# A change to a kernel

A Trainium2 kernel in raw Bass. Each change is traced through the code before it is run; then its result is given, and at the end why.

## The inputs

From the reference program:

~~~python
kernel_name = 'mk_seq_postln_d1_jaxref_r8_812c93'
~~~

The reference program's inputs, by name, type and shape:

~~~text
L0_attn_hidden_states: float32 [4, 256, 256]
L0_attn_W_in: float32 [10304, 256]
L0_attn_conv_w: float32 [6144, 4]
L0_attn_conv_b: float32 [6144]
L0_attn_dt_bias: float32 [64]
L0_attn_A_log: float32 [64]
L0_attn_D: float32 [64]
L0_attn_norm_weight: float32 [4096]
L0_attn_W_out: float32 [256, 4096]
L0_ffn_sim_matrix: float32 [256, 32]
L0_ffn_gates: float32 [32]
L0_ffn_w_q: float32 [32, 64, 256]
L0_ffn_w_k: float32 [32, 64, 256]
L0_ffn_w_v: float32 [32, 64, 256]
L0_ffn_o_weights: float32 [32, 64, 256]
~~~

## The kernel

This version passes the check below. Parts that the changes do not touch are left out, as marked.

~~~python
from contextlib import ExitStack
import concourse.bass as bass
from concourse import mybir
F32 = mybir.dt.float32
F32R = mybir.dt.float32r
BF16 = mybir.dt.bfloat16
ALU = mybir.AluOpType
ACT = mybir.ActivationFunctionType
AX_X = mybir.AxisListType.X
P = 128
BATCH, SEQ, DM = 4, 256, 256
TOK = BATCH * SEQ
NTT = TOK // P
KT = DM // P
HEADS, HD, NSTATE, GROUPS = 64, 64, 128, 8
HG = HEADS // GROUPS
PAIRS = HG // 2
GCH = HG * HD
XT = GCH // P
CONV_T = XT + 2
NT = CONV_T + XT
TAPS = 4
BLK = 3 * P
NPART = 3
HALF = TOK // 2
EPS = 1e-5
EXPERTS, EH = 32, 64
QUART = 4
EHQ = EH // QUART
TOPK = EXPERTS // 2
NEG = -3.4028234663852886e38
CONV_U = 2 * CONV_T
GATE_U = 2 * XT
UNITS = CONV_U + GATE_U
QS = BATCH * PAIRS
BESIDE = [
    [("x0", 1), ("u", 0)], [("x1", 1)], [("s", 1), ("u", 1)], [("u", 2)],
    [("x0", 2)], [("x1", 2), ("u", 3)], [("s", 2), ("u", 4)], [("u", 5), ("q", 0)],
    [("x0", 3)], [("x1", 3), ("u", 6)], [("s", 3)], [("oa", 0), ("ob", 0), ("u", 7)],
    [("u", 8), ("q", 1)], [("oa", 1), ("ob", 1), ("u", 9)], [], [("q", 2), ("oa", 2)],
]
Y_BUF = [0, 1, 2, 0]
SPLIT_T = 5
SHIFTS = 4
BIG = 1e30
MISC = ([("x0", 0), ("x1", 0), ("s", 0)]
        + [use for step in BESIDE for use in step if use[0] not in ("u", "ob")] + [("q", 3), ("oa", 3)])
MISCS = len(MISC)
MISC_AT = {use: i for i, use in enumerate(MISC)}
DT_STEPS, CS_STEPS, LN2 = 3, 29, 47
LN1, V_SEQ, V_NORM, V_EXP, V_ROUTE = 18, 27, 28, 45, 49
CONSTS = 14
def kernel_body(nc, xT, x_rows, w_in, w_dt, conv_wb, dt_bias, a_log, d_norm,
                          w_out, sim, gates, w_v, w_o, out):
    with ExitStack() as ctx:
        def sb(name, shape, dt=F32):
            return ctx.enter_context(nc.sbuf_tensor(name, shape, dt))
        def sem(name):
            return ctx.enter_context(nc.semaphore(name))
        cs_l_dram = nc.dram_tensor("cs_l_dram", (BATCH, NPART, HEADS, BLK), BF16, kind="Internal").ap()
        cs_s_dram = nc.dram_tensor("cs_s_dram", (BATCH, NPART, HEADS, SEQ), BF16, kind="Internal").ap()
        x_hi = sb("x_hi", [P, KT, TOK], F32R)
        x_lo = sb("x_lo", [P, KT, TOK], F32R)
        w_raw = sb("w_raw", [P, 4096])
        w_hi = sb("w_hi", [P, NT, KT, P], F32R)
        w_lo = sb("w_lo", [P, NT, KT, P], F32R)
        conv = [sb(f"conv{k}", [P, CONV_T * TOK]) for k in range(2)]
        gate = sb("gate", [P, XT * TOK])
        xdt = [sb(f"xdt{k}", [P, 2, GCH]) for k in range(2)]
        cs_l = [sb(f"cs_l{k}", [2 * NPART, HG, BLK], BF16) for k in range(2)]
        cs_s = [sb(f"cs_s{k}", [2 * NPART, HG, SEQ], BF16) for k in range(2)]
        mix = [sb(f"mix{k}", [P, 2, BLK]) for k in range(2)]
        score = [sb(f"score{k}", [P, BLK]) for k in range(2)]
        y = [sb(f"y{k}", [P, XT, SEQ]) for k in range(3)]
        shifted = [sb(f"shifted{k}", [P, HALF]) for k in range(SHIFTS)]
        squares = sb("squares", [P, XT, SEQ])
        sq_half = sb("sq_half", [P, 2, SEQ])
        sq_sum = sb("sq_sum", [P, SEQ])
        wo_raw = sb("wo_raw", [P, XT, DM])
        wo_nw = sb("wo_nw", [P, XT, DM])
        acc = sb("acc", [P, NTT, DM])
        dt_tok = sb("dt_tok", [P, NTT, HEADS])
        ident = sb("ident", [P, P])
        ident_b = sb("ident_b", [P, P], BF16)
        above = sb("above", [P, P], BF16)
        ones = sb("ones", [P, P])
        taps_of = [sb(f"taps{k}", [P, CONV_T, TAPS + 1]) for k in range(2)]
        dnw = [sb(f"dnw{k}", [P, 2, XT]) for k in range(2)]
        dtb = sb("dtb", [HEADS, 1])
        alog = sb("alog", [HEADS, 1])
# ... lines 91 to 108 left out
        mean_w = sb("mean_w", [P, 1])
        def head_rows(t, k, w=TOK):
            return t[0:HEADS, k * TOK:k * TOK + w]
        sp_abs, dt_T, abar, cs1, rest = (head_rows(conv[1], k) for k in range(5))
# ... lines 113 to 122 left out
        NB = EHQ * QUART * BATCH
# ... lines 124 to 128 left out
        def bank(name):
            return ctx.enter_context(nc.psum_tensor(name, [P, 512], F32))
        proj = [bank("proj0"), bank("proj1")]
        lmat = ctx.enter_context(nc.psum_tensor("lmat", [P, 2, 512], F32))
# ... lines 133 to 153 left out
        pool_step = sem("pool_step")
# ... lines 155 to 157 left out
        conv_done = sem("conv_done")
        gate_done = sem("gate_done")
        silu_done = sem("silu_done")
# ... lines 161 to 169 left out
        sqsum_done = sem("sqsum_done")
# ... lines 171 to 181 left out
        def misc_no(g, kind, b):
            return g * MISCS + MISC_AT[(kind, b)]
        def misc_bank(kind, b):
            return misc[MISC_AT[(kind, b)] % 2]
        def unit_bank(u):
            return lmat[:, u - 2 * SPLIT_T, :] if 2 * SPLIT_T <= u < CONV_U else proj[u % 2][:, :]
        def conv_tile(k, j):
            return conv[k][:, j * TOK:(j + 1) * TOK]
        block = ctx.enter_context(nc.Block())
        @block.sync
        def _(sp):
# ... lines 193 to 212 left out
            def load_cs(g, b):
                h = slice(HG * g, HG * g + HG) if isinstance(g, int) else bass.ds(HG * g, HG)
                sp.dma_start(cs_l[b % 2][0:NPART, :, :], cs_l_dram[b, :, h, :]).then_inc(cs_loaded[b % 2], 16)
                sp.dma_start(cs_s[b % 2][NPART:2 * NPART, :, :], cs_s_dram[b, :, h, :]) \
                    .then_inc(cs_loaded[b % 2], 16)
            load_cs(0, 0)
            load_cs(0, 1)
            def step(g, k, weights, next_group):
                def turn_cs(b):
                    if b < 2 or next_group:
                        sp.wait_ge(l_ready, QS * g + PAIRS * (b + 1))
                        if b < 2:
                            load_cs(g, b + 2)
                        else:
                            load_cs(g + 1, b - 2)
                turn_cs(0)
                if weights:
                    sp.wait_ge(conv_done, CONV_U * (g + 1))
                    sp.dma_start(taps_of[k][:, :, :], conv_wb[g + 2]).then_inc(taps_loaded[k], 16)
                    sp.wait_ge(w_lo_done, 2 * g + 4)
                    sp.dma_start(w_raw[:, 0:NT * KT * P], w_in[g + 2]).then_inc(w_loaded, 16)
                if next_group:
                    sp.wait_ge(gated, 1 + BATCH * g)
                    sp.dma_start(dnw[1 - k][:, :, :], d_norm[g + 1]).then_inc(dnw_loaded[1 - k], 16)
                    sp.wait_ge(wo_scaled, g + 1)
                    sp.dma_start(wo_raw[:, :, :], w_out[g + 1]).then_inc(wo_loaded, 16)
                for b in range(1, BATCH):
                    turn_cs(b)
# ... lines 241 to 257 left out
        def _(pe):
            def unit(n, u):
                j, half = (u // 2, u % 2) if u < CONV_U else \
                    (CONV_T + (u - CONV_U) % XT, (u - CONV_U) // XT)
                if u == 0:
                    pe.wait_ge(w_lo_done, 2 * n + 1)
                if u == 2 * SPLIT_T:
                    pe.wait_ge(w_lo_done, 2 * n + 2)
                if u in (0, 1):
                    if not (isinstance(n, int) and n == 0):
                        pe.wait_ge(gate_done, GATE_U * n - 1 + u)
                elif u < 2 * SPLIT_T:
                    pe.wait_ge(mid_taps, CONV_U * n + u - 1)
                elif u < CONV_U:
                    if not (isinstance(n, int) and n == 0):
                        pe.wait_ge(mix_done, QS * n + 1)
                elif u < CONV_U + 2:
                    pe.wait_ge(mid_taps, CONV_U * n + u - CONV_U + 2 * SPLIT_T - 1)
                else:
                    pe.wait_ge(gate_done, GATE_U * n + u - CONV_U - 1)
                parts = [(w, x, k) for k in range(KT) for w, x in ((w_hi, x_hi), (w_hi, x_lo), (w_lo, x_hi))]
                for i, (w, x, k) in enumerate(parts):
                    mm = pe.matmul(unit_bank(u), lhsT=w[:, j, k, :],
                                   rhs=x[:, k, half * HALF:(half + 1) * HALF],
                                   start=(i == 0), stop=(i == len(parts) - 1))
                mm.then_inc(proj_ready, 1)
            def misc_wait(g, kind, b):
                pe.wait_ge(misc_free, misc_no(g, kind, b) + 1)
            def turn(g, k, b, c):
                if b == 0 and c == 0:
                    pe.wait_ge(silu_done, 3 * g + 3)
                misc_wait(g, f"x{c}", b)
                for j in range(XT):
                    mm = pe.transpose(misc_bank(f"x{c}", b)[:, j * P:(j + 1) * P],
                                      conv_tile(k, j)[:, b * SEQ + c * P:b * SEQ + (c + 1) * P], ident[:, :])
                mm.then_inc(misc_ready, 1)
            def scores(g, k, b):
                misc_wait(g, "s", b)
                bt, ct = conv_tile(k, XT), conv_tile(k, XT + 1)
                t0 = b * SEQ
                pe.matmul(misc_bank("s", b)[:, 0:SEQ], lhsT=bt[:, t0:t0 + P], rhs=ct[:, t0:t0 + SEQ],
                          start=True, stop=True)
                pe.matmul(misc_bank("s", b)[:, SEQ:BLK], lhsT=bt[:, t0 + P:t0 + SEQ],
                          rhs=ct[:, t0 + P:t0 + SEQ], start=True, stop=True).then_inc(misc_ready, 1)
            def differences(g, q):
                b, p = q // PAIRS, q % PAIRS
                if p == 0:
                    pe.wait_ge(cs_loaded[b % 2], 32 * (2 * g + b // 2 + 1))
                pe.wait_ge(mix_done, QS * g + q + 1)
                for i in range(2):
                    h = 2 * p + i
                    diag = lmat[:, i, 0:BLK].rearrange("p (c l) -> p c l", c=3)[:, 0:3:2, :]
                    pe.matmul(diag, lhsT=ident_b[:, :], rhs=above[:, :].unsqueeze(1).to_broadcast([P, 2, P]),
                              start=True, stop=False, skip_group_check=True)
                    pe.matmul(lmat[:, i, 0:SEQ], lhsT=cs_s[b % 2][:, h, 0:P], rhs=cs_l[b % 2][:, h, 0:SEQ],
                              start=False, stop=False, skip_group_check=True)
                    mm = pe.matmul(lmat[:, i, SEQ:BLK], lhsT=cs_s[b % 2][:, h, P:SEQ],
                                   rhs=cs_l[b % 2][:, h, SEQ:BLK], start=False, stop=True,
                                   skip_group_check=True)
                mm.then_inc(l_ready, 1)
            def mixed(g, q):
                b, p = q // PAIRS, q % PAIRS
                pe.wait_ge(mix_done, QS * g + q + 2)
                pe.wait_ge(y_free, QS * g + q + 1)
                yp = yps[q % 2]
                for i in range(2):
                    ch = slice((2 * p + i) * HD, (2 * p + i + 1) * HD)
                    pe.matmul(yp[i * HD:(i + 1) * HD, P:SEQ], lhsT=xdt[b % 2][:, 1, ch],
                              rhs=mix[q % 2][:, i, SEQ:BLK], start=True, stop=False,
                              skip_group_check=True)
                for i in range(2):
                    ch = slice((2 * p + i) * HD, (2 * p + i + 1) * HD)
                    mm = pe.matmul(yp[i * HD:(i + 1) * HD, 0:SEQ], lhsT=xdt[b % 2][:, 0, ch],
                                   rhs=mix[q % 2][:, i, 0:SEQ], start=False, stop=True,
                                   skip_group_check=True)
                mm.then_inc(y_ready, 1)
            def sum_squares(g, b):
                misc_wait(g, "q", b)
                pe.wait_ge(sqsum_done, BATCH * g + b + 1)
                for t in range(2):
                    mm = pe.matmul(misc_bank("q", b)[:, t:t + 1], lhsT=sq_sum[:, t * P:(t + 1) * P],
                                   rhs=ones[:, 0:1], start=True, stop=True)
                mm.then_inc(misc_ready, 1)
            def project_out(g, b, t):
                if t == 0:
                    misc_wait(g, "oa", b)
                    if b == 0:
                        pe.wait_ge(wo_scaled, g + 1)
                for j in range(XT):
                    mm = pe.matmul(misc_bank("oa", b)[:, t * DM:(t + 1) * DM],
                                   lhsT=y[Y_BUF[b]][:, j, t * P:(t + 1) * P], rhs=wo_nw[:, j, :],
                                   start=(j == 0), stop=(j == XT - 1))
                if t == 1:
                    mm.then_inc(misc_ready, 1)
            def open_group(g, k):
                turn(g, k, 0, 0)
                turn(g, k, 0, 1)
                scores(g, k, 0)
                differences(g, 0)
            def step(g, k, project):
                for q in range(QS):
                    if q >= 1:
                        differences(g, q)
                        mixed(g, q - 1)
                    for what, i in BESIDE[q]:
                        if what == "u":
                            if project:
                                unit(g + 1, i)
                        elif what in ("x0", "x1"):
                            turn(g, k, i, int(what[1]))
                        elif what == "s":
                            scores(g, k, i)
                        elif what == "q":
                            sum_squares(g, i)
                        else:
                            project_out(g, i, ("oa", "ob").index(what))
                def units(first, count):
                    if project:
                        for u in range(first, first + count):
                            unit(g + 1, u)
                project_out(g, BATCH - 2, 1)
                mixed(g, QS - 1)
                units(2 * SPLIT_T, 6)
                sum_squares(g, BATCH - 1)
                units(2 * SPLIT_T + 6, 1)
                project_out(g, BATCH - 1, 0)
                units(2 * SPLIT_T + 7, 1)
                project_out(g, BATCH - 1, 1)
                units(2 * SPLIT_T + 8, 2)
                if project:
                    open_group(g + 1, 1 - k)
            pe.wait_ge(x_lo_done, 1)
            pe.wait_ge(small_loaded, 16 * 5)
            for half in range(2):
                for k in range(KT):
                    mm = pe.matmul(proj[half][0:HEADS, :], lhsT=wdt[:, k, :],
                                   rhs=x_raw[:, k, half * HALF:(half + 1) * HALF],
                                   start=(k == 0), stop=(k == KT - 1))
                mm.then_inc(dt_ps, 1)
            pe.wait_ge(consts, CONSTS)
            pe.wait_ge(v_step, DT_STEPS)
            for t in range(NTT):
                mm = pe.transpose(misc[0][:, t * HEADS:(t + 1) * HEADS], dt_T[:, t * P:(t + 1) * P],
                                  ident[0:HEADS, 0:HEADS])
            mm.then_inc(dt_ps, 1)
            for u in range(UNITS):
                unit(0, u)
            open_group(0, 0)
            with pe.Fori(0, (GROUPS - 2) // 2) as i:
                step(2 * i, 0, True)
                step(2 * i + 1, 1, True)
            step(GROUPS - 2, 0, True)
            step(GROUPS - 1, 1, False)
            for t in range(NTT):
                pe.wait_ge(tail_v, LN1 + t)
                if t % 2 == 0 and t >= 4:
                    pe.wait_ge(tail_a, t // 2 - 1)
                for k in range(KT):
                    mm = pe.transpose(proj[(t // 2) % 2][:, k * SEQ + (t % 2) * P:k * SEQ + (t % 2 + 1) * P],
                                      acc[:, t, k * P:(k + 1) * P], ident[:, :])
                if t % 2 == 1:
                    mm.then_inc(tail_pe, 1)
            for k in range(KT):
                for b in range(BATCH):
                    for t in range(2):
                        mm = pe.matmul(yps[0][:, k * BATCH + b:k * BATCH + b + 1],
                                       lhsT=acc[:, 2 * b + t, k * P:(k + 1) * P], rhs=mean_w[:, :],
                                       start=(t == 0), stop=(t == 1))
            mm.then_inc(tail_pe, 1)
            pe.wait_ge(tail_v, V_SEQ)
            for k in range(KT):
# ... lines 429 to 433 left out
            for k in range(KT):
                mm = pe.matmul(yps[1][0:BATCH, 64:65], lhsT=seqsq[:, k, :], rhs=ones[:, 0:1],
                               start=(k == 0), stop=(k == KT - 1))
            mm.then_inc(tail_pe, 1)
            pe.wait_ge(tail_v, V_ROUTE)
            for w in range(2):
                mm = pe.matmul(yps[0][:, 16 + w * BATCH:16 + (w + 1) * BATCH],
                               lhsT=small[:, 12 + 4 * w:16 + 4 * w, :], rhs=ident[0:BATCH, 0:BATCH],
                               start=True, stop=True)
            mm.then_inc(tail_pe, 1)
            pe.wait_ge(tail_v, V_ROUTE + 2)
            pe.wait_ge(experts_loaded, 16 * 2 * QUART)
            for w, src, dst in ((0, wv_sb, misc[0]), (1, wo_sb, misc[1])):
                for k in range(KT):
                    for h in range(EHQ):
                        c0 = (k * EHQ + h) * QUART * BATCH
                        mm = pe.matmul(dst[:, c0:c0 + QUART * BATCH], lhsT=src[:, h, k * P:(k + 1) * P],
                                       rhs=route[:, w, :, :], start=True, stop=True)
                mm.then_inc(tail_pe, 1)
            for b in range(BATCH):
                if b == 0:
# ... lines 455 to 457 left out
                for k in range(KT):
                    mm = pe.matmul(proj[b % 2][0:EH, 0:SEQ], lhsT=wvT[:, k, :, b],
                                   rhs=x1T[:, k, b * SEQ:(b + 1) * SEQ], start=(k == 0), stop=(k == KT - 1))
                mm.then_inc(tail_pe, 1)
                if b == 1:
                    pe.wait_ge(tail_v, V_ROUTE + 3)
                    for bb in range(BATCH):
                        for k in range(KT):
                            mm = pe.transpose(lmat[0:EH, bb // 2, (bb % 2) * DM + k * P:(bb % 2) * DM + (k + 1) * P],
                                              woT[:, k, :, bb], ident[:, :])
                    mm.then_inc(wo_turned, 1)
            pe.wait_ge(tail_v, V_ROUTE + 4)
            for t in range(NTT):
# ... lines 471 to 477 left out
        def _(act):
            def split_hi(n, part):
                lo, hi = (0, SPLIT_T) if part == 0 else (SPLIT_T, NT)
                act.wait_ge(w_loaded, 16 * n + 16)
                if not (isinstance(n, int) and n == 0):
                    act.wait_ge(proj_ready, UNITS * n - (UNITS - 2 * SPLIT_T if part == 0 else 0))
                act.activation(w_hi[:, lo:hi, :, :].rearrange("p t k c -> p (t k c)"),
                               w_raw[:, lo * KT * P:hi * KT * P], ACT.Copy).then_inc(w_hi_done, 1)
            def first_tap(n, k, u, loads):
                j, half = u // 2, u % 2
                if u == 0 and not (isinstance(n, int) and n < 1):
                    act.wait_ge(gated, 1 + BATCH * (n - 1))
                if u == 0:
                    act.wait_ge(taps_loaded[k], 16 * (loads + 1))
                act.wait_ge(proj_ready, UNITS * n + u + 1)
                act.activation(conv_tile(k, j)[:, half * HALF:(half + 1) * HALF], unit_bank(u), ACT.Identity,
                               bias=taps_of[k][:, j, TAPS:TAPS + 1],
                               scale=taps_of[k][:, j, TAPS - 1:TAPS])
            def oldest_tap(n, k, u):
                if not (isinstance(n, int) and n == 0 and u < SHIFTS):
                    act.wait_ge(conv_done, CONV_U * n + u - SHIFTS + 1)
                j = u // 2
                src = unit_bank(u).rearrange("p (b t) -> p b t", t=SEQ)[:, :, 0:SEQ - TAPS + 1]
                dst = shifted[u % SHIFTS][:, :].rearrange("p (b t) -> p b t", t=SEQ)[:, :, TAPS - 1:SEQ]
                act.activation(dst, src, ACT.Identity, scale=taps_of[k][:, j, 0:1]).then_inc(old_tap, 1)
            def silu(n, k, i):
                act.wait_ge(conv_done, CONV_U * n + 4 * (i + 1))
                v = conv[k][:, 2 * i * TOK:2 * (i + 1) * TOK]
                act.activation(v, v, ACT.Silu).then_inc(silu_done, 1)
            def gate_unit(n, u):
                half, j = u // XT, u % XT
                if j == 0:
                    if not (isinstance(n, int) and n == 0):
                        act.wait_ge(gated, 1 + BATCH * (n - 1) + 2 * half + 2)
                    elif half == 0:
                        act.wait_ge(cs_stored, 2 * 16 * BATCH)
                act.wait_ge(proj_ready, UNITS * n + CONV_U + u + 1)
                act.activation(gate[:, j * TOK + half * HALF:j * TOK + (half + 1) * HALF],
                               proj[u % 2][:, :], ACT.Silu).then_inc(gate_done, 1)
            def silus_and_gates(n, k, last):
                if last is not None:
                    square(*last)
                gate_unit(n, 0)
                gate_unit(n, 1)
                silu(n, k, 0)
                gate_unit(n, 2)
                gate_unit(n, 3)
                silu(n, k, 1)
                gate_unit(n, 4)
                gate_unit(n, 5)
                silu(n, k, 2)
                gate_unit(n, 6)
                gate_unit(n, 7)
            def square(g, b):
                act.wait_ge(gated, 1 + BATCH * g + b + 1)
                act.activation(squares[:, :, :], y[Y_BUF[b]][:, :, :], ACT.Square).then_inc(sq_done, 1)
            def step(turn, k, project, split):
                g = 2 * turn + k
                def units_of(q):
                    return [u for what, u in BESIDE[q] if what == "u" and project]
                def first_taps(q):
                    for u in units_of(q):
                        first_tap(g + 1, 1 - k, u, turn + k)
                def oldest_taps(q):
                    for u in units_of(q):
                        oldest_tap(g + 1, 1 - k, u)
                for q in range(QS):
                    b, p = q // PAIRS, q % PAIRS
                    if q >= 1:
                        first_taps(q - 1)
                    act.wait_ge(l_ready, QS * g + q + 1)
                    act.activation(lmat[:, :, 0:BLK], lmat[:, :, 0:BLK], ACT.Exp, scale=-1.0).then_inc(exp_done, 1)
                    if q >= 1:
                        oldest_taps(q - 1)
                    if p == 2 and b >= 1:
                        square(g, b - 1)
                    if q == 5 and project:
                        split_hi(g + 1, 1)
                    if q == 15 and split:
                        split_hi(g + 2, 0)
                first_taps(QS - 1)
                oldest_taps(QS - 1)
                if project:
                    for u in range(2 * SPLIT_T, CONV_U):
                        first_tap(g + 1, 1 - k, u, turn + k)
                        oldest_tap(g + 1, 1 - k, u)
                    silus_and_gates(g + 1, 1 - k, (g, BATCH - 1))
                else:
                    square(g, BATCH - 1)
            act.wait_ge(x_loaded, 16)
            act.activation(x_hi[:, :, :], x_raw, ACT.Copy).then_inc(x_hi_done, 1)
            split_hi(0, 0)
            split_hi(0, 1)
            act.wait_ge(dt_ps, 2)
            act.wait_ge(small_loaded, 16 * 5)
            for half in range(2):
# ... lines 574 to 577 left out
            act.activation(sp_abs, sp_abs, ACT.Exp, scale=-1.0).then_inc(a_step, 1)
            act.activation(neg_a[:, :], alog[:, :], ACT.Exp).then_inc(a_step, 1)
            act.wait_ge(a_step, 4)
            act.activation(sp_abs, sp_abs, ACT.Ln, bias=1.0).then_inc(a_step, 1)
            act.activation(simsq[:, :, :], simw[:, :, :], ACT.Square).then_inc(a_step, 1)
            act.activation(sig[:, :], sig[:, :], ACT.Sigmoid).then_inc(a_step, 1)
            for u in range(CONV_U):
                first_tap(0, 0, u, 0)
                oldest_tap(0, 0, u)
            silus_and_gates(0, 0, None)
            split_hi(1, 0)
            with act.Fori(0, (GROUPS - 2) // 2) as i:
                step(i, 0, True, True)
                step(i, 1, True, True)
            step(GROUPS // 2 - 1, 0, True, False)
            step(GROUPS // 2 - 1, 1, False, False)
            for b in range(BATCH):
                act.wait_ge(tail_pe, b + 1)
                act.activation(x1T[:, :, b * SEQ:(b + 1) * SEQ],
# ... lines 597 to 606 left out
        def _(dve):
            steps = [0]
            def chain(ins):
                steps[0] += 1
                ins.then_inc(v_step, 1)
                dve.wait_ge(v_step, steps[0])
            def taps(n, k, u):
                j, half = u // 2, u % 2
                dve.wait_ge(old_tap, CONV_U * n + u + 1)
                src = unit_bank(u).rearrange("p (b t) -> p b t", t=SEQ)
                dst = conv_tile(k, j)[:, half * HALF:(half + 1) * HALF].rearrange("p (b t) -> p b t", t=SEQ)
                for s in range(1, TAPS - 1):
                    ins = dve.scalar_tensor_tensor(
                        out=dst[:, :, s:SEQ], in0=src[:, :, 0:SEQ - s], scalar=taps_of[k][:, j, TAPS - 1 - s:TAPS - s],
                        in1=dst[:, :, s:SEQ], op0=ALU.mult, op1=ALU.add)
                    if s < TAPS - 2:
                        ins.then_inc(tap_step, 1)
                        dve.wait_ge(tap_step, (TAPS - 3) * (CONV_U * n + u) + s)
                    else:
                        ins.then_inc(mid_taps, 1)
            def take_x(g, b, c):
                dve.wait_ge(misc_ready, misc_no(g, f"x{c}", b) + 1)
                src = misc_bank(f"x{c}", b)[:, :].rearrange("p (h c) -> p h c", h=HG)
                h0 = bass.ds(HG * g, HG) if not isinstance(g, int) else slice(HG * g, HG * g + HG)
                dts = dt_tok[:, 2 * b + c, h0].unsqueeze(2).to_broadcast([P, HG, HD])
                dve.tensor_tensor(xdt[b % 2][:, c, :].rearrange("p (h c) -> p h c", h=HG), src, dts,
                                  ALU.mult).then_inc(misc_free, 1)
            def take_score(g, b):
                dve.wait_ge(misc_ready, misc_no(g, "s", b) + 1)
                dve.tensor_copy(score[b % 2][:, :], misc_bank("s", b)[:, 0:BLK]).then_inc(misc_free, 1)
            def mixing(g, q):
                b = q // PAIRS
                if q % PAIRS == 0:
                    dve.wait_ge(misc_free, misc_no(g, "s", b) + 3)
                dve.wait_ge(exp_done, QS * g + q + 1)
                dve.tensor_tensor(mix[q % 2][:, :, :], lmat[:, :, 0:BLK],
                                  score[b % 2][:, :].unsqueeze(1).to_broadcast([P, 2, BLK]),
                                  ALU.mult).then_inc(mix_done, 1)
            def take_y(g, k, q):
                b, p = q // PAIRS, q % PAIRS
                dve.wait_ge(y_ready, QS * g + q + 1)
                ins = dve.scalar_tensor_tensor(
                    out=y[Y_BUF[b]][:, p, :], in0=conv_tile(k, p)[:, b * SEQ:(b + 1) * SEQ], scalar=dnw[k][:, 0, p:p + 1],
                    in1=yps[q % 2][:, 0:SEQ], op0=ALU.mult, op1=ALU.add)
                ins.then_inc(y_free, 1)
            def take_var(g, b):
                dve.wait_ge(misc_ready, misc_no(g, "q", b) + 1)
                dve.tensor_scalar(var[b % 2][:, :], misc_bank("q", b)[:, 0:2], 1.0 / GCH, EPS,
                                  ALU.mult, ALU.add).then_inc(misc_free, 1)
            def take_out(g, b):
                dve.wait_ge(misc_ready, misc_no(g, "oa", b) + 1)
                dve.wait_ge(rstd_done, BATCH * g + b + 1)
                dve.wait_ge(acc_done, BATCH * g + b + 1)
                for t in range(2):
                    a = acc[:, 2 * b + t, :]
                    ins = dve.scalar_tensor_tensor(out=a, in0=misc_bank("oa", b)[:, t * DM:(t + 1) * DM],
                                                   scalar=rstd[b % 2][:, t:t + 1], in1=a,
                                                   op0=ALU.mult, op1=ALU.add)
                    ins.then_inc(acc_done if t == 0 else misc_free, 1)
            def step(turn, k, project):
                g = 2 * turn + k
                dve.wait_ge(dnw_loaded[k], 16 * (turn + 1))
                def all_taps(q):
                    for what, u in BESIDE[q]:
                        if what == "u" and project:
                            taps(g + 1, 1 - k, u)
                def take(q):
                    for what, b in BESIDE[q]:
                        if what in ("x0", "x1"):
                            take_x(g, b, int(what[1]))
                        elif what == "s":
                            take_score(g, b)
                        elif what == "q":
                            take_var(g, b)
                        elif what == "ob":
                            take_out(g, b)
                for q in range(QS):
                    mixing(g, q)
                    if q >= 1:
                        take_y(g, k, q - 1)
                        take(q - 1)
                        all_taps(q - 1)
                all_taps(QS - 1)
                take(QS - 1)
                take_y(g, k, QS - 1)
                if project:
                    for u in range(2 * SPLIT_T, CONV_U):
                        taps(g + 1, 1 - k, u)
                take_out(g, BATCH - 2)
                take_var(g, BATCH - 1)
                take_out(g, BATCH - 1)
                if project:
                    open_group(g + 1)
            def open_group(g):
                take_x(g, 0, 0)
                take_x(g, 0, 1)
                take_score(g, 0)
# ... lines 704 to 711 left out
            for half in range(2):
                chain(dve.tensor_scalar(dt_T[:, half * HALF:(half + 1) * HALF], proj[half][0:HEADS, :],
                                        dtb[:, :], 0.0, ALU.add, ALU.max))
            dve.wait_ge(a_step, 5)
            chain(dve.tensor_tensor(dt_T, dt_T, sp_abs, ALU.add))
            chain(dve.tensor_scalar(abar, dt_T, neg_a[:, :], None, ALU.mult))
            dve.wait_ge(consts, CONSTS)
            for t in range(NTT):
                cols = slice(t * P, (t + 1) * P)
                chain(dve.tensor_tensor_scan(cs1[:, cols], ones[0:HEADS, :], abar[:, cols], 0.0,
                                             ALU.mult, ALU.add))
            for b in range(BATCH):
                e0 = b * SEQ + P - 1
# ... lines 725 to 756 left out
            def tail(ins, wait=True):
                tv[0] += 1
                ins.then_inc(tail_v, 1)
                if wait:
                    dve.wait_ge(tail_v, tv[0])
# ... lines 762 to 828 left out
            dve.wait_ge(v_step, steps[0])
            dve.tensor_scalar(lnv[:, :], bna[:, :, 1], EPS, None, ALU.add).then_inc(v_step, 1)
            steps[0] += 1
            assert steps[0] == LN2, steps[0]
# ... lines 833 to 837 left out
        def _(pool):
            def split_lo(n, part):
                lo, hi = (0, SPLIT_T) if part == 0 else (SPLIT_T, NT)
                pool.wait_ge(w_hi_done, 2 * n + 1 + part)
                pool.tensor_tensor(w_lo[:, lo:hi, :, :].rearrange("p t k c -> p (t k c)"),
                                   w_raw[:, lo * KT * P:hi * KT * P],
                                   w_hi[:, lo:hi, :, :].rearrange("p t k c -> p (t k c)").bitcast(F32),
                                   ALU.subtract).then_inc(w_lo_done, 1)
            def scale_out_weights(g, k, loads):
                pool.wait_ge(dnw_loaded[k], 16 * (loads + 1))
                pool.wait_ge(wo_loaded, 16 * g + 16)
                pool.tensor_tensor(wo_nw[:, :, :], wo_raw[:, :, :],
                                   dnw[k][:, 1, :].unsqueeze(2).to_broadcast([P, XT, DM]),
                                   ALU.mult).then_inc(wo_scaled, 1)
            def add_oldest(n, k, u):
                j, half = u // 2, u % 2
                pool.wait_ge(mid_taps, CONV_U * n + u + 1)
                dst = conv_tile(k, j)[:, half * HALF:(half + 1) * HALF] \
                    .rearrange("p (b t) -> p b t", t=SEQ)[:, :, TAPS - 1:SEQ]
                src = shifted[u % SHIFTS][:, :].rearrange("p (b t) -> p b t", t=SEQ)[:, :, TAPS - 1:SEQ]
                pool.tensor_tensor(dst, dst, src, ALU.add).then_inc(conv_done, 1)
            def gate_y(g, b):
                pool.wait_ge(y_free, QS * g + PAIRS * (b + 1) + 2)
                if b % 2 == 0:
                    pool.wait_ge(gate_done, GATE_U * g + XT * (b // 2 + 1))
                gv = gate[:, :].rearrange("p (j t) -> p j t", j=XT)[:, :, b * SEQ:(b + 1) * SEQ]
                pool.tensor_tensor(y[Y_BUF[b]][:, :, :], y[Y_BUF[b]][:, :, :], gv, ALU.mult).then_inc(gated, 1)
            def sum_tiles(g, b):
                pool.wait_ge(sq_done, BATCH * g + b + 1)
                pool.tensor_tensor(sq_half[:, :, :], squares[:, 0:2, :], squares[:, 2:4, :], ALU.add) \
                    .then_inc(pool_step, 1)
                pool.wait_ge(pool_step, BATCH * g + b + 1)
                pool.tensor_tensor(sq_sum[:, :], sq_half[:, 0, :], sq_half[:, 1, :], ALU.add).then_inc(sqsum_done, 1)
            def root(g, b):
                pool.wait_ge(misc_free, misc_no(g, "q", b) + 3)
                pool.tensor_tensor(rstd[b % 2][:, :], var[b % 2][:, :], mhalf[:, 0:2], ALU.pow) \
                    .then_inc(rstd_done, 1)
            def step(turn, k, split, next_group):
                g = 2 * turn + k
                split_rest = not (k == 1 and not next_group)
                def add_units(units):
                    if split_rest:
                        for u in units:
                            add_oldest(g + 1, 1 - k, u)
                for q in range(1, QS):
                    b = q // PAIRS - 1
                    if q in (9, 14):
                        root(g, b - 1)
                    if q % PAIRS == 0:
                        gate_y(g, b)
                    add_units([u for what, u in BESIDE[q - 1] if what == "u"])
                    if q >= PAIRS and q % PAIRS == 2:
                        sum_tiles(g, b)
                    if q == 7 and split_rest:
                        split_lo(g + 1, 1)
                gate_y(g, BATCH - 1)
                root(g, BATCH - 2)
                add_units(range(2 * SPLIT_T, CONV_U))
                sum_tiles(g, BATCH - 1)
                if split:
                    split_lo(g + 2, 0)
                root(g, BATCH - 1)
                if next_group:
                    pool.wait_ge(misc_ready, misc_no(g, "oa", BATCH - 1) + 1)
                    scale_out_weights(g + 1, 1 - k, turn + k)
            pool.memset(ident[:, :], 0.0).then_inc(consts, 1)
            pool.memset(above[:, :], BIG).then_inc(consts, 1)
            pool.memset(ones[:, :], 1.0).then_inc(consts, 1)
# ... lines 906 to 919 left out
            pool.tensor_tensor(x_lo[:, :, :], x_raw, x_hi[:, :, :].bitcast(F32), ALU.subtract) \
                .then_inc(x_lo_done, 1)
            split_lo(0, 0)
            split_lo(0, 1)
            pool.wait_ge(small_loaded, 16 * 5)
            scale_out_weights(0, 0, 0)
            pool.memset(small[:, :, :], 0.0).then_inc(gated, 1)
            for u in range(CONV_U):
                add_oldest(0, 0, u)
            split_lo(1, 0)
# ... lines 930 to 943 left out
def kernel(L0_attn_hidden_states, L0_attn_W_in, L0_attn_conv_w, L0_attn_conv_b, L0_attn_dt_bias, L0_attn_A_log,
# ... lines 945 to 953 left out
    def by_group(a, tiles):
        return a.reshape(GROUPS, tiles, P, *a.shape[1:])
# ... lines 956 to 961 left out
    arrays = {
# ... lines 963 to 972 left out
        "gates": np.tile(np.asarray(L0_ffn_gates).reshape(1, EXPERTS), (BATCH, 1)),
# ... lines 974 to 978 left out
    for name, a in arrays.items():
        arrays[name] = a = np.ascontiguousarray(a)
        args.append(nc.dram_tensor(name, a.shape, mybir.dt.from_np(a.dtype), kind="ExternalInput").ap())
    out = nc.dram_tensor("out", (BATCH, SEQ, DM), F32, kind="ExternalOutput").ap()
# ... lines 983 to 986 left out
~~~

## The check

Each version is built for the chip and then run in the instruction-level simulator with its race detector on. The run must end, and the outputs must be finite and agree with the reference within bounds. A version can fail by a data race, a semaphore race, a deadlock, NaN or inf, wrong values, a read of memory that it has not written, or a refusal by the build. The simulator fills memory that was never written with NaN and refuses most reads of bytes that still belong to an earlier tile.

## Change 1, to the kernel above

~~~diff
--- before.py
+++ after.py
@@ -34,17 +34,17 @@
 UNITS = CONV_U + GATE_U
 QS = BATCH * PAIRS
 BESIDE = [
-    [("x0", 1), ("u", 0)], [("x1", 1)], [("s", 1), ("u", 1)], [("u", 2)],
-    [("x0", 2)], [("x1", 2), ("u", 3)], [("s", 2), ("u", 4)], [("u", 5), ("q", 0)],
-    [("x0", 3)], [("x1", 3), ("u", 6)], [("s", 3)], [("oa", 0), ("ob", 0), ("u", 7)],
-    [("u", 8), ("q", 1)], [("oa", 1), ("ob", 1), ("u", 9)], [], [("q", 2), ("oa", 2)],
+    [("x0", 1), ("u", 0)], [("x1", 1), ("u", 1)], [("s", 1)], [("u", 2)],
+    [("x0", 2), ("u", 3)], [("x1", 2), ("u", 4)], [("s", 2)], [("u", 5)],
+    [("x0", 3), ("u", 6)], [("x1", 3), ("u", 7)], [("s", 3)], [("u", 8), ("q", 0)],
+    [("oa", 0), ("ob", 0)], [("u", 9), ("q", 1)], [("oa", 1), ("ob", 1)], [("q", 2)],
 ]
 Y_BUF = [0, 1, 2, 0]
 SPLIT_T = 5
 SHIFTS = 4
 BIG = 1e30
 MISC = ([("x0", 0), ("x1", 0), ("s", 0)]
-        + [use for step in BESIDE for use in step if use[0] not in ("u", "ob")] + [("q", 3), ("oa", 3)])
+        + [use for step in BESIDE for use in step if use[0] not in ("u", "ob")] + [("oa", 2), ("q", 3), ("oa", 3)])
 MISCS = len(MISC)
 MISC_AT = {use: i for i, use in enumerate(MISC)}
 DT_STEPS, CS_STEPS, LN2 = 3, 29, 47
@@ -75,7 +75,7 @@
         shifted = [sb(f"shifted{k}", [P, HALF]) for k in range(SHIFTS)]
         squares = sb("squares", [P, XT, SEQ])
         sq_half = sb("sq_half", [P, 2, SEQ])
-        sq_sum = sb("sq_sum", [P, SEQ])
+        sq_sum = [sb(f"sq_sum{k}", [P, SEQ]) for k in range(2)]
         wo_raw = sb("wo_raw", [P, XT, DM])
         wo_nw = sb("wo_nw", [P, XT, DM])
         acc = sb("acc", [P, NTT, DM])
@@ -285,13 +285,15 @@
                 pe.wait_ge(misc_free, misc_no(g, kind, b) + 1)
             def turn(g, k, b, c):
                 if b == 0 and c == 0:
-                    pe.wait_ge(silu_done, 3 * g + 3)
+                    pe.wait_ge(silu_done, CONV_T * g + XT)
                 misc_wait(g, f"x{c}", b)
                 for j in range(XT):
                     mm = pe.transpose(misc_bank(f"x{c}", b)[:, j * P:(j + 1) * P],
                                       conv_tile(k, j)[:, b * SEQ + c * P:b * SEQ + (c + 1) * P], ident[:, :])
                 mm.then_inc(misc_ready, 1)
             def scores(g, k, b):
+                if b == 0:
+                    pe.wait_ge(silu_done, CONV_T * (g + 1))
                 misc_wait(g, "s", b)
                 bt, ct = conv_tile(k, XT), conv_tile(k, XT + 1)
                 t0 = b * SEQ
@@ -335,7 +337,7 @@
                 misc_wait(g, "q", b)
                 pe.wait_ge(sqsum_done, BATCH * g + b + 1)
                 for t in range(2):
-                    mm = pe.matmul(misc_bank("q", b)[:, t:t + 1], lhsT=sq_sum[:, t * P:(t + 1) * P],
+                    mm = pe.matmul(misc_bank("q", b)[:, t:t + 1], lhsT=sq_sum[b % 2][:, t * P:(t + 1) * P],
                                    rhs=ones[:, 0:1], start=True, stop=True)
                 mm.then_inc(misc_ready, 1)
             def project_out(g, b, t):
@@ -352,6 +354,7 @@
             def open_group(g, k):
                 turn(g, k, 0, 0)
                 turn(g, k, 0, 1)
+                unit(g, UNITS - 1)
                 scores(g, k, 0)
                 differences(g, 0)
             def step(g, k, project):
@@ -375,15 +378,18 @@
                     if project:
                         for u in range(first, first + count):
                             unit(g + 1, u)
+                mixed(g, QS - 1)
+                units(2 * SPLIT_T, 1)
+                project_out(g, BATCH - 2, 0)
+                units(2 * SPLIT_T + 1, 1)
                 project_out(g, BATCH - 2, 1)
-                mixed(g, QS - 1)
-                units(2 * SPLIT_T, 6)
+                units(CONV_U, 3)
                 sum_squares(g, BATCH - 1)
-                units(2 * SPLIT_T + 6, 1)
+                units(CONV_U + 3, 1)
                 project_out(g, BATCH - 1, 0)
-                units(2 * SPLIT_T + 7, 1)
+                units(CONV_U + 4, 1)
                 project_out(g, BATCH - 1, 1)
-                units(2 * SPLIT_T + 8, 2)
+                units(CONV_U + 5, 2)
                 if project:
                     open_group(g + 1, 1 - k)
             pe.wait_ge(x_lo_done, 1)
@@ -400,7 +406,7 @@
                 mm = pe.transpose(misc[0][:, t * HEADS:(t + 1) * HEADS], dt_T[:, t * P:(t + 1) * P],
                                   ident[0:HEADS, 0:HEADS])
             mm.then_inc(dt_ps, 1)
-            for u in range(UNITS):
+            for u in range(UNITS - 1):
                 unit(0, u)
             open_group(0, 0)
             with pe.Fori(0, (GROUPS - 2) // 2) as i:
@@ -501,8 +507,8 @@
                 dst = shifted[u % SHIFTS][:, :].rearrange("p (b t) -> p b t", t=SEQ)[:, :, TAPS - 1:SEQ]
                 act.activation(dst, src, ACT.Identity, scale=taps_of[k][:, j, 0:1]).then_inc(old_tap, 1)
             def silu(n, k, i):
-                act.wait_ge(conv_done, CONV_U * n + 4 * (i + 1))
-                v = conv[k][:, 2 * i * TOK:2 * (i + 1) * TOK]
+                act.wait_ge(conv_done, CONV_U * n + 2 * (i + 1))
+                v = conv_tile(k, i)
                 act.activation(v, v, ACT.Silu).then_inc(silu_done, 1)
             def gate_unit(n, u):
                 half, j = u // XT, u % XT
@@ -514,20 +520,11 @@
                 act.wait_ge(proj_ready, UNITS * n + CONV_U + u + 1)
                 act.activation(gate[:, j * TOK + half * HALF:j * TOK + (half + 1) * HALF],
                                proj[u % 2][:, :], ACT.Silu).then_inc(gate_done, 1)
-            def silus_and_gates(n, k, last):
-                if last is not None:
-                    square(*last)
-                gate_unit(n, 0)
-                gate_unit(n, 1)
-                silu(n, k, 0)
-                gate_unit(n, 2)
-                gate_unit(n, 3)
-                silu(n, k, 1)
-                gate_unit(n, 4)
-                gate_unit(n, 5)
-                silu(n, k, 2)
-                gate_unit(n, 6)
-                gate_unit(n, 7)
+            def silus_and_gates(n, k):
+                for u in range(GATE_U):
+                    gate_unit(n, u)
+                    if u < CONV_T:
+                        silu(n, k, u)
             def square(g, b):
                 act.wait_ge(gated, 1 + BATCH * g + b + 1)
                 act.activation(squares[:, :, :], y[Y_BUF[b]][:, :, :], ACT.Square).then_inc(sq_done, 1)
@@ -551,7 +548,7 @@
                         oldest_taps(q - 1)
                     if p == 2 and b >= 1:
                         square(g, b - 1)
-                    if q == 5 and project:
+                    if q == 3 and project:
                         split_hi(g + 1, 1)
                     if q == 15 and split:
                         split_hi(g + 2, 0)
@@ -561,7 +558,9 @@
                     for u in range(2 * SPLIT_T, CONV_U):
                         first_tap(g + 1, 1 - k, u, turn + k)
                         oldest_tap(g + 1, 1 - k, u)
-                    silus_and_gates(g + 1, 1 - k, (g, BATCH - 1))
+                        if u == 2 * SPLIT_T:
+                            square(g, BATCH - 1)
+                    silus_and_gates(g + 1, 1 - k)
                 else:
                     square(g, BATCH - 1)
             act.wait_ge(x_loaded, 16)
@@ -584,7 +583,7 @@
             for u in range(CONV_U):
                 first_tap(0, 0, u, 0)
                 oldest_tap(0, 0, u)
-            silus_and_gates(0, 0, None)
+            silus_and_gates(0, 0)
             split_hi(1, 0)
             with act.Fori(0, (GROUPS - 2) // 2) as i:
                 step(i, 0, True, True)
@@ -683,12 +682,16 @@
                 for q in range(QS):
                     mixing(g, q)
                     if q >= 1:
-                        take_y(g, k, q - 1)
-                        take(q - 1)
+                        if ("ob", 0) in BESIDE[q - 1]:
+                            take(q - 1)
+                            take_y(g, k, q - 1)
+                        else:
+                            take_y(g, k, q - 1)
+                            take(q - 1)
                         all_taps(q - 1)
+                take_y(g, k, QS - 1)
                 all_taps(QS - 1)
                 take(QS - 1)
-                take_y(g, k, QS - 1)
                 if project:
                     for u in range(2 * SPLIT_T, CONV_U):
                         taps(g + 1, 1 - k, u)
@@ -867,7 +870,7 @@
                 pool.tensor_tensor(sq_half[:, :, :], squares[:, 0:2, :], squares[:, 2:4, :], ALU.add) \
                     .then_inc(pool_step, 1)
                 pool.wait_ge(pool_step, BATCH * g + b + 1)
-                pool.tensor_tensor(sq_sum[:, :], sq_half[:, 0, :], sq_half[:, 1, :], ALU.add).then_inc(sqsum_done, 1)
+                pool.tensor_tensor(sq_sum[b % 2][:, :], sq_half[:, 0, :], sq_half[:, 1, :], ALU.add).then_inc(sqsum_done, 1)
             def root(g, b):
                 pool.wait_ge(misc_free, misc_no(g, "q", b) + 3)
                 pool.tensor_tensor(rstd[b % 2][:, :], var[b % 2][:, :], mhalf[:, 0:2], ALU.pow) \
@@ -881,19 +884,21 @@
                             add_oldest(g + 1, 1 - k, u)
                 for q in range(1, QS):
                     b = q // PAIRS - 1
-                    if q in (9, 14):
-                        root(g, b - 1)
+                    if q == 3 and split_rest:
+                        split_lo(g + 1, 1)
                     if q % PAIRS == 0:
                         gate_y(g, b)
-                    add_units([u for what, u in BESIDE[q - 1] if what == "u"])
+                    if q == 12:
+                        root(g, 0)
+                    if q == 14:
+                        root(g, 1)
                     if q >= PAIRS and q % PAIRS == 2:
                         sum_tiles(g, b)
-                    if q == 7 and split_rest:
-                        split_lo(g + 1, 1)
+                    add_units([u for what, u in BESIDE[q - 1] if what == "u"])
                 gate_y(g, BATCH - 1)
                 root(g, BATCH - 2)
+                sum_tiles(g, BATCH - 1)
                 add_units(range(2 * SPLIT_T, CONV_U))
-                sum_tiles(g, BATCH - 1)
                 if split:
                     split_lo(g + 2, 0)
                 root(g, BATCH - 1)
~~~

### Trace

1. The hunks in order.
 - BESIDE and MISC: units u1 to u9, q0, q1, oa0, oa1 and oa2 move. The order of the `misc` banks follows MISC.
 - `sq_sum` becomes two buffers, indexed `b % 2` in `sum_squares` and `sum_tiles`.
 - `turn` waits `silu_done` at CONV_T*g + XT. `scores` with b == 0 gets a new wait at CONV_T*(g+1).
 - `open_group` on PE issues `unit(g, UNITS - 1)`. The step's tail is reordered, and the prologue runs one unit fewer.
 - ACT: six one-tile silus alternate with gates, `square(g, 3)` sits after unit 10, and `split_hi` moves to q == 3.
 - DVE: `take` and `take_y` swap at the "ob 0" step, and `take_y(15)` moves up.
 - Pool: roots, `split_lo`, `sum_tiles` and `add_units` move.

2. Constants: XT=4, CONV_T=6, CONV_U=12, GATE_U=8, UNITS=20. The new PE tail issues 10, 11, 12–14, 15, 16, 17–18, and `open_group` issues 19, twenty per group. The prologue issues 0–18 and then 19. `proj_ready` therefore still counts 20 per group, as `UNITS * n + u + 1` needs.

3. Does MISC match production and release? Indices: x0,x1,s of b=0 are 0–2; b=1 3–5; b=2 6–8; b=3 9–11; q0 12, oa0 13, q1 14, oa1 15, q2 16, oa2 17, q3 18, oa3 19. PE issues them in that order: q2 at q=15, then `project_out(2,0)`, `sum_squares(3)`, `project_out(3,0)`. DVE releases take(11)=q0, take(12)=oa0, take(13)=q1, take(14)=oa1, take(15)=q2, then oa2, q3, oa3. MISCS stays 20, so bank parity holds across groups.

4. Can `misc_wait` hang? Use i waits `misc_free` at i+1. The +3 forms imply two initial credits, whose lines are left out, so use i-2 must be free. q0 at PE q=11 needs x1 of b=3, freed at DVE q=10. oa0 at q=12 needs s3, freed at DVE q=11. q1 at q=13 needs q0, freed at DVE q=12. oa1 at q=14 needs oa0, freed at DVE q=13. q2 at q=15 needs q1, freed at DVE q=14. oa2 needs oa1, freed at DVE q=15. All come earlier in the handshake.

5. Is y[0] overwritten early? Y_BUF[3] is 0, so `take_y(12)` rewrites batch 0's buffer, and oa0 is now in BESIDE[12]. At DVE q=13, `("ob", 0) in BESIDE[q - 1]` runs `take(12)` first. `take_out(0)` waits `misc_ready` for oa0, which PE raises after its last read of y[0]; `square(0)` is older than `sum_squares(0)`, which precedes oa0. The swap closes this.

6. Does that swap block? `take_out(0)` needs `rstd_done`. `root(0)` at Pool q=12 needs `take_var(0)` at DVE q=12, and before it `gate_y(2)` needs `take_y(11)`, also DVE q=12. Then `take_y(12)` needs `mixed(12)`, which PE issues at q=13 after `mixing(13)`, already issued on DVE. `mixed(14)` needs `take_y(12)`, which has then run. No cycle.

7. Pool q=14: `root(1)` needs take(13), DVE q=14, from `sum_squares(1)` at PE q=13, from `sum_tiles(1)` at Pool q=10. Then `sum_tiles(2)` needs `square(2)` at ACT q=14, whose `gated` count comes from `gate_y(2)` at Pool q=12. Then u9's add needs DVE's all_taps(13). Forward only.

8. Is `sq_sum[b % 2]` reused safely? `sum_tiles(2)` follows `root(0)`, which proves `take_var(0)` and so `sum_squares(0)`. `sum_tiles(3)` follows `root(1)`. Next group's b=0 follows `root(2)`, b=1 follows `root(3)`. The new buffer adds 1 KiB per partition; printed buffers come to about 201 KiB against roughly 208, and lines 91 to 108 are left out, so the total cannot be formed.

9. `squares` is single. `square(3)` waits `gated` of `gate_y(3)`, which Pool runs after `sum_tiles(2)`. For var and rstd, `take_var(2)` follows `take_out(0)`, which waited for `root(0)`; `root(2)` waits for `take_var(2)`, which follows `take_out(0)` on DVE.

10. Unit banks. Unit 2 (PE q=3) needs taps(0), DVE q=1. Unit 3 (q=4) needs taps(1), DVE q=2. Unit 4 (q=5) needs taps(2), DVE q=4. Unit 5 (q=7) needs taps(3), DVE q=5. Unit 7 (q=9) needs taps(5), DVE q=8. Unit 8 (q=11) needs taps(6), DVE q=9. Unit 9 (q=13) needs taps(7), DVE q=10. Units 12 and 13 wait `mid_taps` 9 and 10 of the group, freeing proj[0] and proj[1].

11. `shifted` reuse: oldest_tap(8) at ACT q=12 needs add 4, at Pool q=6 behind `sum_tiles(0)`, which needs `square(0)` at ACT q=6. oldest_tap(9) at ACT q=14 needs add 5, Pool q=8. oldest_tap(11) needs add 7, Pool q=10. These close.

12. `split_hi(g+1, 1)` at q=3 waits `proj_ready` 20(g+1), including unit 19 of g. That unit is issued in `open_group(g)` before `differences(g, 0)`, so it precedes step g. `split_lo` at Pool q=3 waits for this `w_hi_done`, and before it lie only adds 0 and 1, needing DVE q=1 and q=2. Its write of `w_lo` is ordered behind unit 19 through the same chain.

13. Group end. `take_y(15)` needs `mixed(15)`, now directly after q=15. `gate_y(3)` follows, then `root(2)` after take(15). ACT runs unit 10's taps, `square(3)`, unit 11's taps. DVE taps 10 need only the first, and taps 11 follow `square(3)`, which needs `gate_y(3)`, after `take_y(15)` already issued. `sum_tiles(3)` then adds 10 and 11. `take_out(2)` needs `root(2)`, which is before them on Pool. `sum_squares(3)` sits after unit 14, which needs gate 0 only, after ACT's unit 11 taps. `project_out(3,0)` needs `take_out(2)`. No cycle.

14. Silus. ACT runs gate0, silu0, … gate5, silu5, gate6, gate7. The first turn needs four silus, tiles 0–3, exactly what it transposes. Unit 19 needs gate_done 8g+6, that is gate 5, and comes before the `scores` wait on silu5; silu5 needs only `conv_done`. Gate 6 needs unit 18, issued earlier. No circular wait, in the prologue either.

15. Could `differences(g+1, 0)` overwrite lmat while units 10 and 11 are being tapped? Its own `mix_done` wait is already met. The first `turn`'s `silu_done` wait alone would not cover it. `scores` waits silu5, so `conv_done` 12, so both `mid_taps`. PE order puts `differences` behind that wait, and matmuls complete in program order by the Trainium skill on TensorE.

16. `mix[q%2]`: mixing(q) needs exp(q), from differences(q), issued after mixed(q-2). The last group has no units and keeps the else-branch `square`. conv[1-k] is first rewritten at `first_tap` u0 behind `gated` 1+4g, unchanged.

17. No fault was found. The riskiest new access is lmat reuse in `open_group`, closed by `pe.wait_ge(silu_done, CONV_T * (g + 1))`; next is y[0], closed by the DVE swap. Remaining doubt lies in left-out lines and the space total. The forecast is that it passes.

Verdict before the run: it passes the check (chance of passing: 85 in 100).

### Result

The version passed the check.

## Why change 1 passed

A near version failed with a data race:

~~~text
RaceCondition: Single-core race (core 0)
WRITE(sq_sum) without proper synchronization with prior op READ(sq_sum) which is PE instruction #343, but this WRITE is only synchronized with PE instructions through #320.
Prior Instruction I-855 :  PE Matmult wait:S[sqsum_done]>=R[PE_tmp_852] out=[dt.float32@misc0_set:[[512, 128], [1, 1]]] in=[dt.float32@ones_set:[[128, 128], [1, 1]], dt.float32@sq_sum_set:[[256, 128], [1, 128]]] start_tensor_calc=True stop_tensor_calc=True tile_size=(128, 128) tile_position=(0, 0) 
[cut]
~~~

From that version to this one:

~~~diff
--- before.py
+++ after.py
@@ -76,5 +76,5 @@
         squares = sb("squares", [P, XT, SEQ])
         sq_half = sb("sq_half", [P, 2, SEQ])
-        sq_sum = sb("sq_sum", [P, SEQ])
+        sq_sum = [sb(f"sq_sum{k}", [P, SEQ]) for k in range(2)]
         wo_raw = sb("wo_raw", [P, XT, DM])
         wo_nw = sb("wo_nw", [P, XT, DM])
@@ -338,5 +338,5 @@
                 pe.wait_ge(sqsum_done, BATCH * g + b + 1)
                 for t in range(2):
-                    mm = pe.matmul(misc_bank("q", b)[:, t:t + 1], lhsT=sq_sum[:, t * P:(t + 1) * P],
+                    mm = pe.matmul(misc_bank("q", b)[:, t:t + 1], lhsT=sq_sum[b % 2][:, t * P:(t + 1) * P],
                                    rhs=ones[:, 0:1], start=True, stop=True)
                 mm.then_inc(misc_ready, 1)
@@ -871,5 +871,5 @@
                     .then_inc(pool_step, 1)
                 pool.wait_ge(pool_step, BATCH * g + b + 1)
-                pool.tensor_tensor(sq_sum[:, :], sq_half[:, 0, :], sq_half[:, 1, :], ALU.add).then_inc(sqsum_done, 1)
+                pool.tensor_tensor(sq_sum[b % 2][:, :], sq_half[:, 0, :], sq_half[:, 1, :], ALU.add).then_inc(sqsum_done, 1)
             def root(g, b):
                 pool.wait_ge(misc_free, misc_no(g, "q", b) + 3)
~~~

The riskiest place is reuse of `sq_sum` between Pool's write and PE's read. `BESIDE[11]` now holds ("q", 0), so PE issues `sum_squares(0)` at q=11, while Pool runs `sum_tiles(1)` at q=10 and `root(0)` only at q=12. Nothing Pool waits on before that write shows the batch 0 read is over: the `sq_done` of `square(1)` shows PE only through `differences(10)`, and `pool_step` comes from Pool.

The line that holds is `sq_sum[b % 2]`: batch 1 writes the other buffer. `sum_tiles(2)` follows `root(0)`, whose `misc_free` wait needs `take_var(0)`, after `sum_squares(0)`. `sum_tiles(3)` follows `root(1)`; the next group's batches 0 and 1 follow `root(2)` and `root(3)`.

The near version has one buffer. Its message names a WRITE of `sq_sum` not ordered after a PE Matmult's READ, synchronized only through #320 while the read is #343. The message prints neither batch nor group, but the pair is `sum_tiles(1)` against `sum_squares(0)`: every other `sum_tiles` follows the `root` of the batch before it. The kernel before the change was safe because `root(g, b - 1)` at q=9 preceded `sum_tiles(1)` at q=10.

The rule is in code and message: a rewrite by another engine needs a wait that proves the earlier read finished. On a chip PE could read batch 1's sums (not run).

The trace in hindsight. The forecast was right. Step 8 decided it: two buffers, with `sum_tiles(2)` behind `root(0)` and `sum_tiles(3)` behind `root(1)`; recounted, this holds. It did not say that `sum_tiles(1)` now precedes `root(0)`, the pair that one buffer would expose.

Step 6 is false in "which PE issues at q=13 after `mixing(13)`": `mixed(12)` waits `mix_done` at QS*g + 14, and `differences(0)` in group 0 needs 1 beforehand, so this is `mixing(12)`. No cycle follows either way.

Step 1 is false in "units u1 to u9": u2, u5 and u9 stay at entries 3, 7 and 13 of `BESIDE`. Nothing later rests on it.

Step 4 inferred its two credits from the `+3` waits, as the lines that give them are left out, and step 8's space total rested on left-out buffers; the build settles the space.

To carry over. When a change moves a consumer later than the producer's next write, find the wait that showed the old read was finished, and check that it still comes before that write; if not, check that a second buffer covers exactly that distance.
